# A change to a kernel

A Trainium2 kernel in raw Bass. Each change is traced through the code before it is run; then its result is given, and at the end why.

## The inputs

From the reference program:

~~~python
kernel_name = 'mk_sandwich_d1_jaxref_r4_cb061b'
_drawn_inputs = setup_inputs
def setup_inputs(seed: int=0):
    np.random.seed(seed)
    _w = jnp.asarray
    def _L0_attn_setup():
        import jax, jax.numpy as jnp
        import numpy as np
        import math
        DIM = 256
        HEADS = 16
        HEAD_DIM = DIM // HEADS
        B, N = (1, 1024)
        key = jax.random.key(seed)
        k1, k2, k3, k4 = jax.random.split(key, 4)
        content = jax.random.normal(k1, (B, N, DIM), dtype=jnp.float32)
        Wq = jnp.eye(DIM, dtype=jnp.float32) + 0.02 * jax.random.normal(k2, (DIM, DIM), dtype=jnp.float32)
        Wk = jnp.eye(DIM, dtype=jnp.float32) + 0.02 * jax.random.normal(k3, (DIM, DIM), dtype=jnp.float32)
        Wv = jnp.eye(DIM, dtype=jnp.float32) + 0.02 * jax.random.normal(k4, (DIM, DIM), dtype=jnp.float32)
        return {'content': content, 'Wq': Wq, 'Wk': Wk, 'Wv': Wv}
    _L0_attn_in = _L0_attn_setup()
    def _L0_ffn_setup():
        import jax, jax.numpy as jnp
        import numpy as np
        B, S, D = (4, 512, 256)
        E, K = (8, 2)
        DFF = 4 * D
        key = jax.random.key(seed)
        k1, k2, k3, k4 = jax.random.split(key, 4)
        x = jax.random.normal(k1, (B, S, D), dtype=jnp.float32)
        router_w = jax.random.normal(k2, (D, E), dtype=jnp.float32) * (1.0 / np.sqrt(D))
        w_fc = jax.random.normal(k3, (E, D, DFF), dtype=jnp.float32) * (1.0 / np.sqrt(D))
        w_proj = jax.random.normal(k4, (E, DFF, D), dtype=jnp.float32) * (1.0 / np.sqrt(DFF))
        return {'x': x, 'router_w': router_w, 'w_fc': w_fc, 'w_proj': w_proj}
    _L0_ffn_in = _L0_ffn_setup()
    _d = {'L0_attn_content': _L0_attn_in['content'], 'L0_attn_Wq': _L0_attn_in['Wq'], 'L0_attn_Wk': _L0_attn_in['Wk'], 'L0_attn_Wv': _L0_attn_in['Wv'], 'L0_ffn_router_w': _L0_ffn_in['router_w'], 'L0_ffn_w_fc': _L0_ffn_in['w_fc'], 'L0_ffn_w_proj': _L0_ffn_in['w_proj']}
    _x0 = _d['L0_attn_content']
    _d['L0_attn_content'] = jax.random.normal(jax.random.fold_in(jax.random.key(seed), 1), (4, 1024, 256), dtype=_x0.dtype)
    del _x0
    return _d
def setup_inputs(seed=0):
    import zlib
    import numpy as np
    out = dict(_drawn_inputs(seed))
    spreads = {}
    factors = {}
    for name, (base, spread) in spreads.items():
        noise = np.random.default_rng([zlib.crc32(name.encode()), seed]).standard_normal(out[name].shape)
        drawn = base * np.exp(spread * noise) if base else spread * noise
        out[name] = jnp.asarray(drawn.astype(out[name].dtype))
    for name, factor in factors.items():
        out[name] = (out[name] * factor).astype(out[name].dtype)
    return out
~~~

## The kernel

This version passes the check below. Parts that the changes do not touch are left out, as marked.

~~~python
import concourse.bass as bass
from concourse import mybir
from contextlib import ExitStack
def sandwich(nc, x_d, wq_d, wk_d, wv_d, router_d, wfc_d, wproj_d, out_d):
    F32, BF16, I32, U32 = mybir.dt.float32, mybir.dt.bfloat16, mybir.dt.int32, mybir.dt.uint32
    ACT = mybir.ActivationFunctionType
    ALU = mybir.AluOpType
    AX = mybir.AxisListType
    ds = bass.ds
    P = 128
    NB, N, D = x_d.shape
    H, DH = 16, D // 16
    KC = D // P
    QT = N // P
    NH = NB * H
    TT = NB * QT
    E, _, FF = wfc_d.shape
    FC = FF // P
    TOPK = 2
    NT = TT * TOPK + E - 1
    REG = NB * N + P
    CT = 512
    TPC = CT // P
    CPB = N // CT
    TERMS = 6
    SROWS = TERMS * DH
    Q_SCALE = DH ** -0.5
    EPS = 1e-5
    WSTEP = KC * FF
    assert WSTEP == FC * D and CPB == 2 and N == 1024
    qk_d = nc.dram_tensor("qk_parts", [2, 3, NB * D, N], BF16, kind="Internal").ap()
    xs_d = nc.dram_tensor("expert_in", [E * REG, D], F32, kind="Internal").ap()
    ys_d = nc.dram_tensor("expert_out", [NT * P, D], F32, kind="Internal").ap()
# ... lines 34 to 36 left out
    with ctx:
        def sb(name, shape, dt=F32):
            return ctx.enter_context(nc.sbuf_tensor(name, shape, dt))
        def sem(name):
            return ctx.enter_context(nc.semaphore(name))
# ... lines 42 to 45 left out
        KB = 256
        GH = 4
        NSL = 3
        VW = DH + 1
        GQK = GH * 2 * KB
# ... lines 51 to 54 left out
        qs = [sl[:, 0:GQK].bitcast(BF16).rearrange("p (h n) -> p h n", h=GH) for sl in slots]
        ks = [sl[:, GQK:2 * GQK].bitcast(BF16).rearrange("p (h n) -> p h n", h=GH) for sl in slots]
        NET = 4
# ... lines 58 to 81 left out
        resid = [pb[:, o + s * CT:o + (s + 1) * CT] for s in range(2)]
        ident = sb("ident", [P, P])
        stats = sb("stats", [P, 2, TPC, 6])
        mv = sb("mv", [P, 2, TPC, 2])
        std = sb("std", [P, 2, TPC])
        rstd = sb("rstd", [P, 2, TPC])
        negmax = sb("negmax", [P, 2, QT])
        vone = sb("vone", [P, VW])
        rden = sb("rden", [P, QT, 4])
        mparts = sb("mparts", [P, 2, 3, QT], BF16)
        mres = sb("mres", [P, 2, QT])
        zero8 = sb("zero8", [P, QT])
        mT = sb("mT", [P, P], BF16)
        dmask = sb("dmask", [P, QT])
        identb = sb("identb", [P, P], BF16)
        warm = sb("warm", [P, 2])
        pause = sb("pause", [P, 1])
        causal = sb("causal", [P, P])
        cst0 = sb("cst0", [P, 1])
        router = sb("router", [P, KC, E])
        rt = sb("rt", [P, N])
        po_sb = rt[:, 0:N]
        TE = TPC * E
# ... lines 105 to 143 left out
        NG = 8
        ym = yx_f if NB == 4 else pa
        o = 0
        def piece(n):
            nonlocal o
            o += n
            return ym[:, o - n:o]
# ... lines 151 to 156 left out
        ps = ctx.enter_context(nc.psum_tensor("ps", [P, 8, 512], F32))
        def bk(i):
            return ps[:, i, :]
# ... lines 160 to 173 left out
        s_p2 = sem("s_p2")
        s_p3 = sem("s_p3")
        s_st = [sem(f"s_st{g}") for g in range(4)]
        s_v = sem("s_v")
        s_ve = sem("s_ve")
        s_wfc = sem("s_wfc")
        s_ld = [sem(f"s_ld{i}") for i in range(NSL)]
        s_S = sem("s_S")
        s_max = sem("s_max")
        s_sp = sem("s_sp")
        s_mtp = sem("s_mtp")
        s_mtc = sem("s_mtc")
        s_ex = sem("s_ex")
        s_vc = sem("s_vc")
        s_ST = sem("s_ST")
        s_expB = sem("s_expB")
        s_mask = sem("s_mask")
        s_pv = sem("s_pv")
        s_poz = sem("s_poz")
        s_poc = sem("s_poc")
        s_T4 = sem("s_T4")
        s_rc = sem("s_rc")
        s_norm = sem("s_norm")
# ... lines 197 to 240 left out
        s_o = sem("s_o")
        s_out = [sem(f"s_out{i}") for i in range(NG)]
        s_warm = sem("s_warm")
        block = ctx.enter_context(nc.Block())
        U = GH * QT
        NGR = NH // GH
        MROW = 96
        MR = 3 * QT
        assert SROWS == MROW and N == 1024 and NGR == 16 and QT == 8
        S_ORDER = (0, 7, 6, 1, 2, 5, 4, 3)
        BURSTS = tuple((i, hf) for hf in range(2) for i in range(QT))
        NBU = len(BURSTS)
        NCH = NBU * GH
        LAG_M, LAG_E, LAG_B, LAG_P = 9, 10, 7, 2
        NPC = 2
        def diagonal(b):
            i, hf = BURSTS[b]
            return hf == i // 4
        def upper(b):
            i, hf = BURSTS[b]
            return min(max((i + 1) * P - hf * 512, 0), 512)
        NDG = sum(diagonal(b) for b in range(NBU))
        at_chunk = [U + LAG_B + U * c // NCH for c in range(NCH)]
        at_mask = [at_chunk[GH * b + GH - 1] for b in range(NBU)]
        at_piece = [at_mask[n // NPC] + LAG_P + n % NPC for n in range(NPC * NBU)]
        ends = [max(b for b in range(NBU) if BURSTS[b][1] == hf) for hf in range(2)]
        at_poc = [at_piece[NPC * b + NPC - 1] + 1 for b in ends]
        at_turn = [x + 2 for x in at_poc]
        at_norm = [x + 2 for x in at_turn]
        def segments(b, piece):
            up = upper(b)
            if up == 0:
                return [("v", 256 * piece, 256 * piece + 256)]
            if not diagonal(b):
                return [("n", 256 * piece, 256 * piece + 256)]
            masked = ("d", up - P, up)
            return {128: [[("n", 0, 128), masked], [("v", 128, 512)]],
                    256: [[("n", 0, 256), masked], [("v", 256, 512)]],
                    384: [[("n", 0, 384)], [("v", 384, 512), masked]],
                    512: [[("n", 0, 256)], [("n", 256, 512), masked]]}[up][piece]
        at_m = [QT * hl + LAG_M for hl in range(GH)]
        at_parts = [QT * hl + QT for hl in range(GH)]
        at_ex = [QT * hl + LAG_E for hl in range(GH)]
        AT_VH = U - 2
        def due(at, k):
            return [(n, x // U) for n, x in enumerate(at) if x % U == k]
        events = [(c, back) for k in range(U) for c, back in due(at_chunk, k)]
        assert len(events) % 2 == 0 and NCH % 2 == 0
        at_event = {c: n for n, (c, back) in enumerate(events)}
        def ebank(c):
            return 4 + at_event[c] % 2
        def live(p, back):
            return not isinstance(p, int) or 0 <= p - back < NGR
        def free_bank(pe, p, c):
            m, pp = at_event[c] - 2, p
            while True:
                if m < 0:
                    m, pp = m + len(events), pp - 1
                    if isinstance(pp, int) and pp < 0:
                        return
                cc, back = events[m]
                if not live(pp, back):
                    m -= 2
                    continue
                pe.wait_ge(s_expB, NCH * (pp - back) + cc + 1)
                return
        PV0 = [at_piece[NPC * (b + 1 - QT)] for b in ends]
        for hl, x in enumerate(at_m):
            hf = hl in (1, 2)
            assert all((x - y) % U < (PV0[hf] - y) % U for y in (at_norm[hf] + 1,))
        assert [x // U for x in at_norm] == [1, 2] and [x // U for x in PV0] == [1, 1]
        M_BANK = (6, 7, 7, 6)
        M_BEFORE_PV = (GH + 1, GH + 3)
        CRT, CRP = 5, 3
        NCONST = 26
        def wait_pos(eng, s, v):
            if isinstance(v, int) and v <= 0:
                return
            eng.wait_ge(s, v)
        def groups(eng, body):
            for p in range(NSL):
                body(p, p)
            with eng.Fori(0, (NGR - 1 - NSL) // NSL) as r:
                for u in range(NSL):
                    body(NSL * r + (NSL + u), u)
            for p in range(NGR - 1, NGR + 2):
                body(p, p % NSL)
        def chunk_steps(eng, step):
            for cc in range(CPB):
                step(0, cc, NB > 1 or cc + 1 < CPB)
            if NB > 2:
                with eng.Fori(1, NB - 1) as b:
                    for cc in range(CPB):
                        step(b, cc, True)
            if NB > 1:
                for cc in range(CPB):
                    step(NB - 1, cc, cc + 1 < CPB)
        @block.sync
        def _(sp):
# ... lines 340 to 344 left out
            def store_parts(b, cc):
                c = CPB * b + cc
                for g in range(4):
                    sp.wait_ge(s_p3, 4 * c + g + 1)
                    ty, cg = divmod(g, KC)
                    sp.dma_start(qk_d[ty, :, ds(b * D + cg * P, P), cc * CT:(cc + 1) * CT]
                                 .rearrange("s r t -> r s t"), parts[g]).then_inc(s_st[g], 16)
            def load_next(b, cc):
                sp.wait_ge(s_xt, KC * (CPB * b + cc + 1))
                sp.dma_start(xc[cc], x_t[:, ds((CPB * (b + 1) + cc) * TPC, TPC), :]).then_inc(s_x[cc], 16)
# ... lines 355 to 359 left out
            Q_TERMS, K_TERMS = (0, 1, 2, 0, 1, 0), (0, 0, 0, 1, 1, 2)
            def load_group(g, u):
                for ty, (dst, terms) in enumerate(((qs[u], Q_TERMS), (ks[u], K_TERMS))):
                    for r, part in enumerate(terms):
                        sp.dma_start(dst[r * DH:(r + 1) * DH, :, :],
                                     qk_d[ty, part, ds(g * (GH * DH), GH * DH), :].rearrange("(h d) n -> d h n", d=DH))\
                          .then_inc(s_ld[u], 16)
            for cc in range(CPB):
                store_parts(NB - 1, cc)
# ... lines 369 to 381 left out
            def load_wfc(c):
                sp.dma_start(wfc_s[:, c:c + 1, :], wfc_v[:, c:c + 1, :]).then_inc(s_wfc, 16)
            with sp.Fori(0, (NGR - 1 - NSL) // NSL) as r:
                for u in range(NSL):
                    sp.wait_ge(s_ST, NCH * (NSL * r + (u + 1)))
                    load_group(NSL * r + (NSL + u), u)
            sp.wait_ge(s_ST, NCH * (NGR - NSL))
            load_group(NGR - 1, (NGR - 1) % NSL)
            sp.wait_ge(s_pv, NBU * NGR)
            for c in range(E * KC):
                load_wfc(c)
# ... lines 393 to 400 left out
            def fetch(t, s):
                at = sp.value_load(row[0:1, ds(t, 1)], min_val=0, max_val=E * REG - P)
                sp.dma_start(xslot[s], xs_d[ds(at, P), :]).then_inc(s_xs[s], 16)
# ... lines 404 to 408 left out
            def store_tile(t, s):
                sp.wait_ge(s_yo, t + 1)
                sp.dma_start(ys_d[ds(t * P, P), :], yslot[s]).then_inc(s_ys[s], 16)
            def load_tile(t, s):
                sp.wait_ge(s_mt, t - 1)
                fetch(t, s)
            load_tile(2, 0)
            NL = (NT - 3) // 2
# ... lines 417 to 431 left out
        def _(pool):
# ... lines 433 to 474 left out
            def split(b, cc):
                for g in range(4):
                    n = 4 * (CPB * b + cc) + g
                    pool.wait_ge(s_p2, n + 1)
                    pool.tensor_tensor(parts[g][:, 2, :], resid[g % 2], parts[g][:, 1, :],
                                       ALU.subtract).then_inc(s_p3, 1)
# ... lines 481 to 484 left out
            def body(p, u):
                for k in range(U):
                    for hl, back in due(at_parts, k):
                        if not live(p, back):
                            continue
                        h, s = GH * (p - back) + hl, hl % 2
                        nm, parts_ = negmax[:, s, :], mparts[:, s]
                        pool.wait_ge(s_max, QT * h + QT)
                        wait_pos(pool, s_mtp, h - 1)
                        pool.tensor_tensor(parts_[:, 0, :], nm, zero8[:, :], ALU.add).then_inc(s_sp, 1)
                        pool.wait_ge(s_sp, 4 * h + 1)
                        pool.tensor_tensor(mres[:, s, :], nm, parts_[:, 0, :], ALU.subtract).then_inc(s_sp, 1)
                        pool.wait_ge(s_sp, 4 * h + 2)
                        pool.tensor_tensor(parts_[:, 1, :], mres[:, s, :], zero8[:, :], ALU.add).then_inc(s_sp, 1)
                        pool.wait_ge(s_sp, 4 * h + 3)
                        pool.tensor_tensor(parts_[:, 2, :], mres[:, s, :], parts_[:, 1, :],
                                           ALU.subtract).then_inc(s_sp, 1)
                    for hl, back in due(at_ex, k):
                        if not live(p, back):
                            continue
                        h = GH * (p - back) + hl
                        pool.wait_ge(s_mtc, h + 1)
                        pool.tensor_tensor(qs[(u - back) % NSL][MROW:MROW + MR, hl, :]
                                           .rearrange("p (i q) -> p i q", i=QT),
                                           mT[MROW:MROW + MR, :].unsqueeze(1).to_broadcast([MR, QT, P]),
                                           dmask[MROW:MROW + MR, :].unsqueeze(2).to_broadcast([MR, QT, P]),
                                           ALU.mult).then_inc(s_ex, 1)
                        pool.wait_ge(s_ex, h + 1)
                    if k == AT_VH and live(p, 0):
                        wait_pos(pool, s_pv, NBU * (p - 2))
                        pool.tensor_copy(vh[u][:, :, :, 0:DH].rearrange("p h i d -> p (h i) d"),
                                         v_sb[:, ds(p * (GH * QT * DH), GH * QT * DH)]
                                         .rearrange("p (i d) -> p i d", d=DH)).then_inc(s_vc, 1)
                        pool.wait_ge(s_vc, p + 1)
                    for b, back in due(at_mask, k):
                        if not live(p, back) or not diagonal(b):
                            continue
                        g = p - back
                        pool.wait_ge(s_expB, NCH * g + GH * (b + 1))
                        wait_pos(pool, s_pv, NBU * g + b - NET + 1)
                        q = upper(b) - P
                        pool.tensor_tensor(md_sb[b % NET], et_sb[b % NET][:, :, q:q + P], causal[:, :].unsqueeze(1).to_broadcast([P, GH, P]),
                                           ALU.mult).then_inc(s_mask, 1)
                        pool.wait_ge(s_mask, NDG * g + sum(diagonal(x) for x in range(b + 1)))
            groups(pool, body)
            pool.wait_ge(s_xin, 16)
            pool.wait_ge(s_norm, 2 * NGR)
            pool.memset(zero, 0.0).then_inc(s_zero, 1)
            def add_x1(g):
                pool.wait_ge(s_y2, g + 1)
                pool.tensor_tensor(x1[:, g * TPC:(g + 1) * TPC, :], x1[:, g * TPC:(g + 1) * TPC, :],
                                   yx[:, g * TPC:(g + 1) * TPC, :], ALU.add).then_inc(s_add, 1)
            def scatter(g):
                pool.wait_ge(s_x2, g + 1)
                pool.wait_ge(s_pos, g + 1)
                for t in range(g * TPC, (g + 1) * TPC):
                    for j in range(TOPK):
                        pool.indirect_dma_start(out=xs_d, in_=yx[:, t, :], in_offset=None,
                                                out_offset=bass.IndirectOffsetOnAxis(ap=pos_in[:, j, t:t + 1], axis=0))\
                            .then_inc(s_sc, 16)
            G = TT // TPC
# ... lines 546 to 562 left out
        def _(act):
            act.wait_ge(s_zero, 1)
            nc.scalar.activation(warm[:, 0:1], cst0[:, 0:1], ACT.Sqrt).then_inc(s_warm, 1)
            def root_c(n, s):
                act.wait_ge(s_var, n + 1)
                nc.scalar.activation(std[:, s, :], mv[:, s, :, 1], ACT.Sqrt).then_inc(s_std, 1)
            def copy_xn(n, s):
                act.wait_ge(s_xt, KC * n + 1)
                wait_pos(act, s_v, 2 * (n - 1))
                nc.scalar.copy(xnT[s][:, 0, :], bk(0)).then_inc(s_xta, 1)
            def project(b, cc, nxt):
                c = CPB * b + cc
                for g in range(4):
# ... lines 576 to 578 left out
                    wait_pos(act, s_st[g], 16 * c)
                    nc.scalar.mul(parts[g][:, 0, :], bk(2 + g), Q_SCALE if g < KC else 1.0).then_inc(s_p1, 1)
                if nxt:
                    copy_xn(c + 1, 1 - cc)
# ... lines 583 to 593 left out
            act.wait_ge(s_warm, 1)
            nc.scalar.activation(warm[:, 1:2], cst0[:, 0:1], ACT.Exp).then_inc(s_warm, 1)
            def body(p, u):
                for k in range(U):
                    for hl, back in due(at_m, k):
                        if not live(p, back):
                            continue
                        h = GH * (p - back) + hl
                        act.wait_ge(s_mtp, h + 1)
                        wait_pos(act, s_ex, h)
                        nc.scalar.copy(mT[MROW:MROW + MR, :],
                                       bk(M_BANK[hl])[MROW:MROW + MR, 0:P]).then_inc(s_mtc, 1)
                    for c, back in due(at_chunk, k):
                        if not live(p, back):
                            continue
                        g, (b, hl) = p - back, divmod(c, GH)
                        act.wait_ge(s_ST, NCH * g + c + 1)
                        wait_pos(act, s_pv, NBU * g + b - NET + 1)
                        nc.scalar.activation(et_sb[b % NET][:, hl, :], bk(ebank(c)), ACT.Exp).then_inc(s_expB, 1)
            groups(act, body)
            act.wait_ge(s_warm, 2)
            nc.scalar.activation(warm[:, 0:1], cst0[:, 0:1], ACT.Sqrt).then_inc(s_warm, 1)
            def root_y(g):
                act.wait_ge(s_vary, g + 1)
                nc.scalar.activation(std[:, 0, :], mv[:, 0, :, 1], ACT.Sqrt).then_inc(s_stdy, 1)
            def root_x(g):
                act.wait_ge(s_varx, g + 1)
                nc.scalar.activation(std[:, 1, :], mv[:, 1, :, 1], ACT.Sqrt).then_inc(s_stdx, 1)
            def copy_x2(g):
                for kc in range(KC):
                    act.wait_ge(s_x2t, KC * g + kc + 1)
                    nc.scalar.copy(x2T[:, kc, :], bk(kc)).then_inc(s_x2e, 1)
            G = TT // TPC
# ... lines 627 to 638 left out
            act.wait_ge(s_d2, TT // TPC)
            nc.scalar.activation(gtmp[:, :], gtmp[:, :], ACT.Exp).then_inc(s_ex2, 1)
            nc.scalar.activation(warm[:, 1:2], cst0[:, 0:1], ACT.Gelu).then_inc(s_warm, 1)
            def mix(t):
                for hf in range(2):
                    act.wait_ge(s_fc, 2 * t + hf + 1)
                    wait_pos(act, s_ht, 2 * t)
                    nc.scalar.activation(hid[:, hf * 512:(hf + 1) * 512], bk(1 + hf), ACT.Gelu).then_inc(s_ge, 1)
                act.wait_ge(s_ht, 2 * t + 1)
                wait_pos(act, s_pr, t)
                nc.scalar.copy(hidT[:, 0:4, :], bk(3).rearrange("p (c t) -> p c t", c=4)).then_inc(s_hea, 1)
# ... lines 650 to 660 left out
        def _(pe):
            pe.wait_ge(s_ident, 1)
            pe.wait_ge(s_w, 64)
            def turn(n, s):
                pe.wait_ge(s_xn, n + 1)
                for kc in range(KC):
                    wait_pos(pe, (s_xta, s_xtd)[kc], n)
                    for t in range(TPC):
                        ins = nc.tensor.transpose(bk(kc)[:, t * P:(t + 1) * P], xc[s][:, t, kc * P:(kc + 1) * P],
                                                  ident[:, :])
                    ins.then_inc(s_xt, 1)
# ... lines 672 to 687 left out
                        for kc in range(KC):
                            ins = nc.tensor.matmul(bk(6 + j)[:, t * D:(t + 1) * D],
                                                   xnT[cc][:, kc, (2 * j + t) * P:(2 * j + t + 1) * P],
                                                   wqkv[:, 2, kc, :], start=(kc == 0), stop=(kc == KC - 1))
                    ins.then_inc(s_v, 1)
            turn(0, 0)
            chunk_steps(pe, project)
            pe.wait_ge(s_res, 4 * NB * CPB)
            pe.wait_ge(s_ve, 2 * NB * CPB)
            def body(p, u):
                for k in range(U):
                    for b, back in due(at_turn, k):
                        if not live(p, back):
                            continue
                        pe.wait_ge(s_poc, 2 * (p - back) + b + 1)
                        for t in range(4):
                            ins = nc.tensor.transpose(bk(6 + b)[:, t * P:(t + 1) * P],
                                                      po_sb[:, (4 * b + t) * P:(4 * b + t + 1) * P], ident[:, :])
                        ins.then_inc(s_T4, 1)
                    if live(p, 0):
                        hl, i = k // QT, S_ORDER[k % QT]
                        if k == 0:
                            pe.wait_ge(s_ld[u], 16 * 2 * TERMS * ((p - u) // NSL + 1) if isinstance(p, int) else
                                       (16 * 2 * TERMS // NSL) * (p + (NSL - u)))
                        wait_pos(pe, s_max, U * p + k - 1)
                        for hf in range(2):
                            ins = nc.tensor.matmul(bk(2 * (k % 2) + hf), qs[u][0:SROWS, hl, i * P:(i + 1) * P],
                                                   ks[u][0:SROWS, hl, hf * 512:(hf + 1) * 512], start=True, stop=True)
                        ins.then_inc(s_S, 1)
                    for hl, back in due(at_m, k):
                        if not live(p, back):
                            continue
                        h = GH * (p - back) + hl
                        pe.wait_ge(s_sp, 4 * h + 4)
                        wait_pos(pe, s_norm, 2 * (p - 2) + M_BANK[hl] - 5 if not isinstance(p, int) or p >= 2 else 0)
                        nc.tensor.matmul(bk(M_BANK[hl])[MROW:MROW + MR, 0:P],
                                         mparts[:, hl % 2].rearrange("p s i -> p (s i)"), identb[:, :],
                                         start=True, stop=True).then_inc(s_mtp, 1)
                    for n, (c, back) in enumerate(due(at_chunk, k)):
                        if n == 1:
                            pieces(p, u, k)
                        if not live(p, back):
                            continue
                        g, (b, hl) = p - back, divmod(c, GH)
                        v, (i, hf) = (u - back) % NSL, BURSTS[b]
                        if b == 0:
                            pe.wait_ge(s_ex, GH * g + hl + 1)
                        free_bank(pe, p, c)
                        nc.tensor.matmul(bk(ebank(c)),
                                         ks[v][0:MROW + MR, hl, i * P:(i + 1) * P],
                                         qs[v][0:MROW + MR, hl, hf * 512:(hf + 1) * 512],
                                         start=True, stop=True).then_inc(s_ST, 1)
            def pieces(p, u, k):
                for n, back in due(at_piece, k):
                    if not live(p, back):
                        continue
                    b, piece = divmod(n, NPC)
                    g, v, (i, hf) = p - back, (u - back) % NSL, BURSTS[b]
                    et, out = et_sb[b % NET], bk(6 + hf)
                    if b == 0 and piece == 0:
                        pe.wait_ge(s_vc, g + 1)
                    if i == 0 and piece == 0:
                        wait_pos(pe, s_norm, 2 * (g - 1) + hf + 1)
                        pe.wait_ge(s_mtc, min(GH * g + M_BEFORE_PV[hf], NH) if isinstance(g, int) else
                                   GH * g + M_BEFORE_PV[hf])
                    if piece == 0:
                        pe.wait_ge(s_expB, NCH * g + GH * (b + 1))
                    for n, (kind, q0, q1) in enumerate(segments(b, piece)):
                        if kind == "d":
                            pe.wait_ge(s_mask, NDG * g + sum(diagonal(x) for x in range(b + 1)))
                        for hl in range(GH):
                            rows, lhs, rhs = {
                                "v": (VW, vh[v][:, hl, i, :], et[:, hl, q0:q1]),
                                "n": (VW, vone[:, :], et[:, hl, q0:q1]),
                                "d": (DH, vh[v][:, hl, i, 0:DH], md_sb[b % NET][:, hl, :])}[kind]
                            ins = nc.tensor.matmul(out[32 * hl:32 * hl + rows, q0:q1], lhs, rhs,
                                                   start=(i == 0 and piece == 0 and n == 0), stop=False, skip_group_check=True)
                    if piece == NPC - 1:
                        ins.then_inc(s_pv, 1)
            pe.wait_ge(s_poz, 1)
            pe.wait_ge(s_const, NCONST)
            groups(pe, body)
            pe.wait_ge(s_expB, NCH * NGR)
            pe.wait_ge(s_max, QT * NH)
            pe.wait_ge(s_norm, 2 * NGR)
            def route(g):
                pe.wait_ge(s_x2, g + 1)
                for kc in range(KC):
                    wait_pos(pe, s_x2e, KC * g + kc - 1)
# ... lines 777 to 788 left out
            def count(g):
                pe.wait_ge(s_oh, g + 1)
                wait_pos(pe, s_rp, CRP * (g - 1) + 1 if g else 0)
                nc.tensor.matmul(rank[:, g * TPC:(g + 1) * TPC, :], lower[:, :], oh_bf[:, g * TPC:(g + 1) * TPC, :],
                                 start=(g == 0), stop=False, skip_group_check=True)
                for t in range(g * TPC, (g + 1) * TPC):
                    ins = nc.tensor.matmul(rank[:, t + 1:TT + 1, :], ones[:, :],
                                           oh_bf[:, t, :].unsqueeze(1).to_broadcast([P, TT - t, E]),
                                           start=False, stop=(t == TT - 1), skip_group_check=True)
                ins.then_inc(s_rank, 1)
            G = TT // TPC
# ... lines 800 to 806 left out
            def transpose_x(t, s):
                pe.wait_ge(s_xs[s], 16 * (t // 2 + 1) if isinstance(t, int) else t * 8 + 8 * (2 - s))
                wait_pos(pe, s_me, t)
                for kc in range(KC):
                    ins = nc.tensor.transpose(bk(0)[:, kc * P:(kc + 1) * P], xslot[s][:, kc * P:(kc + 1) * P],
                                              ident[:, :])
                ins.then_inc(s_mt, 1)
            def first_product(t, off):
                pe.wait_ge(s_me, t + 1)
                for hf in range(2):
                    wait_pos(pe, s_ge, 2 * t + hf - 1)
                    for kc in range(KC):
                        ins = nc.tensor.matmul(bk(1 + hf), xsT[:, kc, :],
                                               wfc[:, ds(off + (kc * FF + hf * 512), 512)],
                                               start=(kc == 0), stop=(kc == KC - 1))
                    ins.then_inc(s_fc, 1)
            def transpose_h(t):
                for hf in range(2):
                    pe.wait_ge(s_ge, 2 * t + hf + 1)
                    wait_pos(pe, (s_hea, s_hed)[hf], t)
                    for c in range(4):
                        ins = nc.tensor.transpose(bk(3 + hf)[:, c * P:(c + 1) * P],
                                                  hid[:, (4 * hf + c) * P:(4 * hf + c + 1) * P], ident[:, :])
                    ins.then_inc(s_ht, 1)
            def second_product(t, s, off):
                wait_pos(pe, s_yo, t - 1)
                pe.wait_ge(s_hea, t + 1)
                for c in range(FC):
                    if c == FC // 2:
                        pe.wait_ge(s_hed, t + 1)
                    ins = nc.tensor.matmul(bk(5 + s)[:, 0:D], hidT[:, c, :], arena[:, ds(off + c * D, D)],
                                           start=(c == 0), stop=(c == FC - 1))
                ins.then_inc(s_pr, 1)
            def expert(t):
                return pe.value_load(tab[0:1, ds(t, 1)], min_val=0, max_val=(E - 1) * WSTEP)
            def step(t, s, first=False, last=False):
                if not first:
                    transpose_h(t - 1)
                if not last:
                    first_product(t, expert(t))
                    if not (isinstance(t, int) and t == NT - 1):
                        transpose_x(t + 1, 1 - s)
                if not first:
                    second_product(t - 1, 1 - s, expert(t - 1))
# ... lines 851 to 863 left out
        def _(dve):
            def ln_stats(src, s, n, s_chain, chain0, s_out_):
                for t in range(n):
                    nc.vector.bn_stats(stats[:, s, t, :], src[t]).then_inc(s_chain, 1)
                dve.wait_ge(s_chain, chain0 + n)
                nc.vector.memset(pause[:, :], 0.0)
                for t in range(n):
                    nc.vector.bn_aggr(mv[:, s, t, :], stats[:, s, t, :]).then_inc(s_chain, 1)
                dve.wait_ge(s_chain, chain0 + 2 * n)
                nc.vector.tensor_scalar(mv[:, s, 0:n, 1], mv[:, s, 0:n, 1], EPS, None, ALU.add).then_inc(s_out_, 1)
            def ln_apply(dst, src, s, n, s_chain, chain1):
                nc.vector.reciprocal(rstd[:, s, 0:n], std[:, s, 0:n]).then_inc(s_chain, 1)
                dve.wait_ge(s_chain, chain1)
                for t in range(n):
                    ins = nc.vector.tensor_scalar(dst[t], src[t], mv[:, s, t, 0:1], rstd[:, s, t:t + 1],
                                                  ALU.subtract, ALU.mult)
                return ins
            CH = 2 * TPC + 1
            def stats_c(n, s, have):
                dve.wait_ge(s_x[s], have)
                ln_stats([xc[s][:, t, :] for t in range(TPC)], s, TPC, s_bn, CH * n, s_var)
            def apply_c(n, s):
                rows = [xc[s][:, t, :] for t in range(TPC)]
                dve.wait_ge(s_std, n + 1)
                ln_apply(rows, rows, s, TPC, s_bn, CH * (n + 1)).then_inc(s_xn, 1)
            def copy_xn(n, s):
                dve.wait_ge(s_xt, KC * (n + 1))
                wait_pos(dve, s_v, 2 * (n - 1))
                nc.vector.tensor_copy(xnT[s][:, 1, :], bk(1)).then_inc(s_xtd, 1)
# ... lines 893 to 915 left out
            def body(p, u):
                for k in range(U):
                    if live(p, 0):
                        hl, i = k // QT, S_ORDER[k % QT]
                        dve.wait_ge(s_S, U * p + k + 1)
                        if k % QT == 0:
                            wait_pos(dve, s_sp, 4 * (GH * p + hl - 1))
                        nc.vector.tensor_reduce(negmax[:, hl % 2, i:i + 1], ps[:, 2 * (k % 2):2 * (k % 2) + 2, :],
                                                AX.XY, ALU.max, negate=True).then_inc(s_max, 1)
                    for b, back in due(at_poc, k):
                        if not live(p, back):
                            continue
                        g = p - back
                        dve.wait_ge(s_pv, NBU * g + ends[b] + 1)
                        wait_pos(dve, s_T4, 2 * (g - 1) + b + 1)
                        nc.vector.tensor_copy(po_sb[:, b * 512:(b + 1) * 512], bk(6 + b)).then_inc(s_poc, 1)
                    for b, back in due(at_norm, k):
                        if not live(p, back):
                            continue
                        g = p - back
                        o4 = bk(6 + b).rearrange("p (i h r) -> p i h r", i=4, h=GH)
                        sl = slice(4 * b, 4 * b + 4)
                        dve.wait_ge(s_T4, 2 * g + b + 1)
                        nc.vector.reciprocal(rden[:, sl, :], o4[:, :, :, DH]).then_inc(s_rc, 1)
                        dve.wait_ge(s_rc, 2 * g + b + 1)
                        hh, bb = (GH * g) % H, (GH * g) // H
                        dst = yx[:, ds(bb * QT + 4 * b, 4), ds(hh * DH, GH * DH)]
                        nc.vector.tensor_tensor(dst.rearrange("p i (h d) -> p i h d", h=GH), o4[:, :, :, 0:DH],
                                                rden[:, sl, :].unsqueeze(3).to_broadcast([P, 4, GH, DH]),
                                                ALU.mult).then_inc(s_norm, 1)
            groups(dve, body)
            dve.wait_ge(s_norm, 2 * NGR)
            dve.wait_ge(s_xin, 16)
            G = TT // TPC
            def rows(buf, g):
                return [buf[:, ds(g * TPC + t, 1), :] for t in range(TPC)]
            def stats_y(g):
                ln_stats(rows(yx, g), 0, TPC, s_bny, CH * g, s_vary)
            def apply_y(g):
                dve.wait_ge(s_stdy, g + 1)
                ln_apply(rows(yx, g), rows(yx, g), 0, TPC, s_bny, CH * (g + 1)).then_inc(s_y2, 1)
            def stats_x(g):
                dve.wait_ge(s_add, g + 1)
                ln_stats(rows(x1, g), 1, TPC, s_bnx, CH * g, s_varx)
            def apply_x(g):
                dve.wait_ge(s_stdx, g + 1)
                ln_apply(rows(yx, g), rows(x1, g), 1, TPC, s_bnx, CH * (g + 1)).then_inc(s_x2, 1)
            rank = bk(3)[:, 0:(TT + 1) * E].rearrange("p (t e) -> p t e", e=E)
            def choose(g):
# ... lines 965 to 987 left out
                nc.vector.tensor_tensor(oh_bf[:, tiles, :], oh[:, 0, tiles, :], oh[:, 1, tiles, :],
                                        ALU.add).then_inc(s_oh, 1)
            def place(g):
                tiles, n = ds(g * TPC, TPC), CRP * g
                dve.wait_ge(s_rank, g + 1)
                nc.vector.tensor_tensor(slot_e, rank[:, tiles, :], region[:, :].unsqueeze(1).to_broadcast([P, TPC, E]),
                                        ALU.add).then_inc(s_rp, 1)
                dve.wait_ge(s_rp, n + 1)
                for j in range(TOPK):
# ... lines 997 to 1004 left out
            def group(g, third, fourth):
                stats_y(g)
                stats_x(g - 1)
                apply_y(g)
                apply_x(g - 1)
                if third:
                    choose(g - 2)
                if fourth:
                    place(g - 3)
# ... lines 1014 to 1029 left out
            def link(ins):
                n_r[0] += 1
                ins.then_inc(s_r, 1)
                dve.wait_ge(s_r, n_r[0])
# ... lines 1034 to 1075 left out
            def copy_x(t):
                dve.wait_ge(s_mt, t + 1)
                wait_pos(dve, s_fc, 2 * t)
                nc.vector.tensor_copy(xsT[:, :, :], bk(0)[:, 0:KC * P].rearrange("p (k t) -> p k t", k=KC))\
                  .then_inc(s_me, 1)
            def copy_h(t):
                dve.wait_ge(s_ht, 2 * t + 2)
                wait_pos(dve, s_pr, t)
                nc.vector.tensor_copy(hidT[:, 4:8, :], bk(4).rearrange("p (c t) -> p c t", c=4)).then_inc(s_hed, 1)
            def copy_y(t, s):
                dve.wait_ge(s_pr, t + 1)
                if not isinstance(t, int) or t >= 2:
                    dve.wait_ge(s_ys[s], 16 * (t // 2) if isinstance(t, int) else 8 * t - 8 * s)
                nc.vector.tensor_copy(yslot[s], bk(5 + s)[:, 0:D]).then_inc(s_yo, 1)
            def mix(t, s):
                if not isinstance(t, int) or t >= 1:
                    copy_h(t - 1)
                if not isinstance(t, int) or t < NT - 1:
                    copy_x(t + 1)
                if not isinstance(t, int) or t >= 1:
                    copy_y(t - 1, 1 - s)
# ... lines 1097 to 1147 left out
_INS = ['L0_attn_content', 'L0_attn_Wq', 'L0_attn_Wk', 'L0_attn_Wv', 'L0_ffn_router_w', 'L0_ffn_w_fc', 'L0_ffn_w_proj']
def kernel(**inputs):
# ... lines 1150 to 1155 left out
    for name in _INS:
        a = _np.ascontiguousarray(inputs[name])
        arrays[f"in_{name}"] = a
        args.append(nc.dram_tensor(f"in_{name}", a.shape, _mybir.dt.from_np(a.dtype), kind="ExternalInput").ap())
    shape = inputs[_INS[0]].shape
    args.append(nc.dram_tensor("out_0", shape, _mybir.dt.float32, kind="ExternalOutput").ap())
# ... lines 1162 to 1165 left out
~~~

## The check

Each version is built for the chip and then run in the instruction-level simulator with its race detector on. The run must end, and the outputs must be finite and agree with the reference within bounds. A version can fail by a data race, a semaphore race, a deadlock, NaN or inf, wrong values, a read of memory that it has not written, or a refusal by the build. The simulator fills memory that was never written with NaN and refuses most reads of bytes that still belong to an earlier tile. The race detector takes semaphore waits and drains, with what follows from them, as order. Queue order serves between TensorE's matmuls and transposes, except in the row-tile case below; on another engine it does not order a compute instruction's write after an earlier compute instruction's read, whatever the distance. It also counts as data races, when nothing orders them, two engines on one PSUM bank and 32-partition quadrant, reads included; two matmuls from different row tiles of one tiling mode into one bank and quadrant; and two Pool instructions in which different Q7 cores both read or both write the same 16 partitions, the cores being counted from each operand's start partition. A wait on an engine's compute instruction covers its earlier compute instructions. Most reads of SBUF or PSUM bytes last written under another tensor's name are refused, padding included.

## Change 1, to the kernel above

~~~diff
--- before.py
+++ after.py
@@ -88,6 +88,8 @@
         negmax = sb("negmax", [P, 2, QT])
         vone = sb("vone", [P, VW])
         rden = sb("rden", [P, QT, 4])
+        den_u = sb("den_u", [P, NSL, GH, QT // 2])
+        den_t = sb("den_t", [P, QT // 2, 4])
         mparts = sb("mparts", [P, 2, 3, QT], BF16)
         mres = sb("mres", [P, 2, QT])
         zero8 = sb("zero8", [P, QT])
@@ -180,6 +182,8 @@
         s_ld = [sem(f"s_ld{i}") for i in range(NSL)]
         s_S = sem("s_S")
         s_max = sem("s_max")
+        s_up = sem("s_up")
+        s_dt = sem("s_dt")
         s_sp = sem("s_sp")
         s_mtp = sem("s_mtp")
         s_mtc = sem("s_mtc")
@@ -247,11 +251,12 @@
         MROW = 96
         MR = 3 * QT
         assert SROWS == MROW and N == 1024 and NGR == 16 and QT == 8
-        S_ORDER = (0, 7, 6, 1, 2, 5, 4, 3)
-        BURSTS = tuple((i, hf) for hf in range(2) for i in range(QT))
+        HQ = QT // 2
+        S_ORDER = (0, 7, 1, 6, 2, 5, 3, 4)
+        BURSTS = tuple((i, 0) for i in range(HQ)) + tuple((i, 1) for i in range(QT))
         NBU = len(BURSTS)
         NCH = NBU * GH
-        LAG_M, LAG_E, LAG_B, LAG_P = 9, 10, 7, 2
+        LAG_M, LAG_E, LAG_B = 9, 10, 6
         NPC = 2
         def diagonal(b):
             i, hf = BURSTS[b]
@@ -260,9 +265,12 @@
             i, hf = BURSTS[b]
             return min(max((i + 1) * P - hf * 512, 0), 512)
         NDG = sum(diagonal(b) for b in range(NBU))
-        at_chunk = [U + LAG_B + U * c // NCH for c in range(NCH)]
+        CHUNKS_IN_4 = (0, 0, 1, 2, 2, 3)
+        PIECES_IN_4 = (4, 5, 7)
+        at_chunk = [U + LAG_B + 4 * (c // 6) + CHUNKS_IN_4[c % 6] for c in range(NCH)]
         at_mask = [at_chunk[GH * b + GH - 1] for b in range(NBU)]
-        at_piece = [at_mask[n // NPC] + LAG_P + n % NPC for n in range(NPC * NBU)]
+        at_piece = [U + LAG_B + 4 * (n // 3) + PIECES_IN_4[n % 3] for n in range(NPC * NBU)]
+        assert all(at_piece[NPC * b] >= at_mask[b] + 2 for b in range(NBU))
         ends = [max(b for b in range(NBU) if BURSTS[b][1] == hf) for hf in range(2)]
         at_poc = [at_piece[NPC * b + NPC - 1] + 1 for b in ends]
         at_turn = [x + 2 for x in at_poc]
@@ -304,13 +312,15 @@
                     continue
                 pe.wait_ge(s_expB, NCH * (pp - back) + cc + 1)
                 return
-        PV0 = [at_piece[NPC * (b + 1 - QT)] for b in ends]
+        begins = [min(b for b in range(NBU) if BURSTS[b][1] == hf) for hf in range(2)]
+        pv0 = [at_piece[NPC * b] for b in begins]
+        M_BANK = (6, 7, 6, 6)
+        M_BEFORE_PV = (GH + 1, GH + 2)
+        M_AFTER_NORM = (2, 2, 1, 2)
         for hl, x in enumerate(at_m):
-            hf = hl in (1, 2)
-            assert all((x - y) % U < (PV0[hf] - y) % U for y in (at_norm[hf] + 1,))
-        assert [x // U for x in at_norm] == [1, 2] and [x // U for x in PV0] == [1, 1]
-        M_BANK = (6, 7, 7, 6)
-        M_BEFORE_PV = (GH + 1, GH + 3)
+            hf = M_BANK[hl] - 6
+            assert 0 < (x - at_norm[hf]) % U < (pv0[hf] - at_norm[hf]) % U
+            assert M_AFTER_NORM[hl] == (at_norm[hf] + (x - at_norm[hf]) % U) // U
         CRT, CRP = 5, 3
         NCONST = 26
         def wait_pos(eng, s, v):
@@ -610,6 +620,14 @@
                         act.wait_ge(s_ST, NCH * g + c + 1)
                         wait_pos(act, s_pv, NBU * g + b - NET + 1)
                         nc.scalar.activation(et_sb[b % NET][:, hl, :], bk(ebank(c)), ACT.Exp).then_inc(s_expB, 1)
+                    if live(p, 0) and k % 2 == 1:
+                        hl, i = k // QT, S_ORDER[(k - 1) % QT]
+                        assert i < HQ
+                        act.wait_ge(s_max, U * p + k)
+                        if k == 1:
+                            wait_pos(act, s_dt, p - 2)
+                        nc.scalar.activation(bk(1), bk(1), ACT.Exp, bias=negmax[:, hl % 2, i:i + 1],
+                                             accum_out=den_u[:, u, hl, i:i + 1]).then_inc(s_up, 1)
             groups(act, body)
             act.wait_ge(s_warm, 2)
             nc.scalar.activation(warm[:, 0:1], cst0[:, 0:1], ACT.Sqrt).then_inc(s_warm, 1)
@@ -711,6 +729,8 @@
                                        (16 * 2 * TERMS // NSL) * (p + (NSL - u)))
                         wait_pos(pe, s_max, U * p + k - 1)
                         for hf in range(2):
+                            if hf == 1 and k % 2 == 0:
+                                wait_pos(pe, s_up, U // 2 * p + k // 2)
                             ins = nc.tensor.matmul(bk(2 * (k % 2) + hf), qs[u][0:SROWS, hl, i * P:(i + 1) * P],
                                                    ks[u][0:SROWS, hl, hf * 512:(hf + 1) * 512], start=True, stop=True)
                         ins.then_inc(s_S, 1)
@@ -719,7 +739,8 @@
                             continue
                         h = GH * (p - back) + hl
                         pe.wait_ge(s_sp, 4 * h + 4)
-                        wait_pos(pe, s_norm, 2 * (p - 2) + M_BANK[hl] - 5 if not isinstance(p, int) or p >= 2 else 0)
+                        past = p - M_AFTER_NORM[hl]
+                        wait_pos(pe, s_norm, 2 * past + M_BANK[hl] - 5 if not isinstance(p, int) or past >= 0 else 0)
                         nc.tensor.matmul(bk(M_BANK[hl])[MROW:MROW + MR, 0:P],
                                          mparts[:, hl % 2].rearrange("p s i -> p (s i)"), identb[:, :],
                                          start=True, stop=True).then_inc(s_mtp, 1)
@@ -932,11 +953,17 @@
                     for b, back in due(at_norm, k):
                         if not live(p, back):
                             continue
-                        g = p - back
+                        g, v = p - back, (u - back) % NSL
                         o4 = bk(6 + b).rearrange("p (i h r) -> p i h r", i=4, h=GH)
                         sl = slice(4 * b, 4 * b + 4)
                         dve.wait_ge(s_T4, 2 * g + b + 1)
-                        nc.vector.reciprocal(rden[:, sl, :], o4[:, :, :, DH]).then_inc(s_rc, 1)
+                        if b == 0:
+                            dve.wait_ge(s_up, U // 2 * (g + 1))
+                            nc.vector.tensor_tensor(den_t[:, :, :], o4[:, :, :, DH],
+                                                    den_u[:, v].rearrange("p h i -> p i h"), ALU.add).then_inc(s_dt, 1)
+                            dve.wait_ge(s_dt, g + 1)
+                        nc.vector.reciprocal(rden[:, sl, :], den_t[:, :, :] if b == 0 else o4[:, :, :, DH])\
+                          .then_inc(s_rc, 1)
                         dve.wait_ge(s_rc, 2 * g + b + 1)
                         hh, bb = (GH * g) % H, (GH * g) // H
                         dst = yx[:, ds(bb * QT + 4 * b, 4), ds(hh * DH, GH * DH)]
~~~

### Trace

1. Hunks in order.
 - Adds SBUF `den_u` [P,3,4,4] and `den_t` [P,4,4], 192 + 64 bytes per partition.
 - Adds semaphores `s_up` and `s_dt`.
 - `S_ORDER` becomes (0,7,1,6,2,5,3,4). `BURSTS` drops (4..7, 0), so NBU = 12 and NCH = 48. `LAG_B` becomes 6 and `LAG_P` goes.
 - `at_chunk` and `at_piece` come from tables of 4 steps.
 - `M_BANK`, `M_BEFORE_PV` and `M_AFTER_NORM` are new, with asserts.
 - ScalarE gains an in-place Exp on bank 1 with `accum_out` into `den_u`, incrementing `s_up`.
 - PE gains a wait on `s_up` before bank 1's matmul, and the `s_norm` wait of the M matmul changes.
 - DVE adds `den_u` to the half-0 denominators through `den_t`, with `s_dt`.

2. Schedule numbers. `at_chunk[c] = 38 + 4*(c//6) + (0,0,1,2,2,3)[c%6]`: c=0,1 at 38, c=2 at 39, c=3,4 at 40, c=5 at 41, c=18,19 at 50, c=20 at 51, c=21,22 at 52, c=47 at 69. The span 38..69 is exactly 32 steps, so modulo U no two blocks overlap. `len(events)` is 48, even.
 `at_piece`: n=0 at 42, 1 at 43, 2 at 45, 3 at 46, 4 at 47, 5 at 49, 6 at 50, 7 at 51, 8 at 53, 9 at 54, ..., 22 at 71, 23 at 73.
 `at_mask` is 40,42,45,48,50,53,56,58,61,64,66,69; first pieces are 42,45,47,50,53,55,58,61,63,66,69,71. Each is at least mask + 2, so that assert holds.

3. Bank asserts. `ends` = [3, 11], `at_poc` = [52,74], `at_turn` = [54,76], `at_norm` = [56,78], `pv0` = [42,53]. For hl=0 the distances are 17 < 18, and 73//32 = 2. For hl=1, 3 < 7 and 81//32 = 2. For hl=2, 1 < 18 and 57//32 = 1. For hl=3, 9 < 18 and 65//32 = 2. All match `M_AFTER_NORM`, so the build passes these lines.
 hl=2 and hl=3 now share bank 6. Is the copy of head h-1 done before M of head h? Pool's `at_ex` for h-1 waits `s_mtc` at h before it issues the parts of h, and M waits `s_sp, 4*h+4`. That chain orders them.
 `M_BEFORE_PV`: bank 6 opens at k=10 after hl=0's M at k=9 (count 4g+5), and bank 7 at k=21 after hl=1's at k=17 (count 4g+6). Both constants agree.

4. The new Exp on bank 1. Even positions of `S_ORDER` give i = 0,1,2,3, and an even k writes banks 0 and 1, so bank 1 holds keys 512..1023 for those queries. `act.wait_ge(s_max, U * p + k)` at odd k means that the reduction of step k-1 has finished, so `negmax` is written and DVE is off the bank. Step k's reduction is on banks 2 and 3.
 PE's next write of bank 1, at k+1, waits for `s_up` of 16p + (k+1)/2, which is exactly this Exp. Does a later reduction overwrite `negmax` under the bias read? DVE waits on `s_S`, which PE increments behind that `s_up` wait, so two heads later the read is finished.
 Operands: ScalarE may read and write fp32 PSUM, and the bias is a [P,1] in SBUF.

5. The denominator sum. `den_t` takes one PSUM input and one SBUF input, which is legal on VectorE. `s_up` at 16(g+1) covers all 16 accumulators of the group. Slot u is reused at p+3, and the wait `s_dt` at p-2 covers group p-3. The dropped bursts (4..7, 0) were all "n" segments, which through `vone` feed only the denominator, so the arithmetic replacement is sound.

6. Who issues the pieces? PE's body holds the only call:
 `for n, (c, back) in enumerate(due(at_chunk, k)):` / `if n == 1:` / `pieces(p, u, k)`.
 The call therefore happens only at a k for which two chunks are due. Before the change, 64 chunks over 32 steps gave two at every k. Now the counts over four steps are 2,1,2,1: offsets 0 and 2 from 38 have two chunks, while offsets 1 and 3 have one. No other printed line calls `pieces`, and the diff leaves this loop alone.

7. Which pieces survive? Piece offsets are 4, 5 and 7, that is 0, 1 and 3 modulo 4. Only offset 0 is a two-chunk step. So pieces n = 0, 3, 6, 9, 12, 15, 18, 21 are issued, and n = 1, 2, 4, 5, 7, 8, and so on never are. `due(at_piece, k)` matches k exactly, so nothing catches them up later. Sixteen of the 24 pieces per group are lost.

8. Effect on `s_pv`. The increment comes with `if piece == NPC - 1`, hence odd n: 3, 9, 15, 21. Group 0 gives 4 increments instead of 12: the first at 46, the second at 54.
 ScalarE waits `s_pv, NBU*g + b - NET + 1`. For g=0, b=4 (c=16..19) it needs 1, which n=3 supplies. For b=5, c=20 at time 51 (body p=1, k=19), it needs 2. Only n=9 at time 54 (p=1, k=22) supplies that.

9. Can PE reach k=22? At p=1, k=20 the S step writes bank 0, then, before hf=1, waits `s_up` at 16*1 + 10 = 26. The 26th Exp is ScalarE's at p=1, k=19, which stands in its program after the c=20 activation of the same k. ScalarE is held there on `s_pv >= 2`. PE runs its queue in program order, so piece n=9 is never issued.
 Even without the `s_up` wait, c=22 at k=20 would need c=20's exp through `free_bank`. The cycle is PE (`s_up` 26) → ScalarE (c=20, `s_pv` 2) → PE (piece 9).
 Could another instruction raise `s_pv`? The printed code increments it only in `pieces`.

10. Anything earlier? Before the stall, the first accumulation opens with n=0, whose `start` is set per quadrant. `et_sb[0]` is overwritten only after `s_pv` ≥ 1, which comes with n=3 and covers n=0. Half 0's evacuation at 52 needs `s_pv` 4 and is never reached, so no incomplete sum or NaN is read. Waits over heads and masks up to that point are met as traced. SBUF growth of 256 bytes is small. Two semaphores are added against the 256 on the core, of which some are reserved; the total cannot be formed from the printed lines.

11. Weighing. The arithmetic, bank reuse and new waits hold. The call of `pieces` under `n == 1` loses every piece at one-chunk steps, and the counts then close a wait cycle in the second body, on every schedule. Wrong sums would follow only if the run got past that point. The hidden parts (choose, combine, kernel, place, project, route) do not bear on this. The forecast is a deadlock at p=1, around k=19 to 20.

Verdict before the run: it deadlocks (chance of passing: 3 in 100).

### Result

The version deadlocked.

~~~text
DeadlockException: Deadlock detected!
simulate(): machine quiescent with 50 timeline(s) still parked — deadlock:
  core 0 I-11000: parked on SemWait { wait: SyncWait { sync_type: semaphore, id: 136, ant_name: Some("s_ST"), wait_mode: sem_ge_reg, wait_value: None, wait_reg: Some("SP_tmp_241") }, receive_overhead_ns: 0 }
  core 0 I-2520: parked on SemWait { wait: SyncWait { sync_type: semaphore, id: 139, ant_name: Some("s_pv"), wait_mode: sem_ge_imm, wait_value: Some(2), wait_reg: None }, receive_overhead_ns: 8 }
  core 0 I-4842: parked on SemWait { wait: SyncWait { sync_type: semaphore, id: 129, ant_name: Some("s_up"), wait_mode: sem_ge_imm, wait_value: Some(26), wait_reg: None }, receive_overhead_ns: 29 }
[cut]
~~~

## Trying a fix

Steps 6 to 9 hold. The parked s_pv >= 2 is ScalarE's wait for c=20, and s_up >= 26 is PE's at p=1, k=20. Every step has one or two due chunks, so the repair must call pieces exactly once at either count, keeping its place before the last chunk.

~~~diff
--- before.py
+++ after.py
@@ -746,5 +746,5 @@
                                          start=True, stop=True).then_inc(s_mtp, 1)
                     for n, (c, back) in enumerate(due(at_chunk, k)):
-                        if n == 1:
+                        if n == len(due(at_chunk, k)) - 1:
                             pieces(p, u, k)
                         if not live(p, back):
~~~

Each k now issues its due pieces once, so group 0 raises s_pv to 2 at time 46, before c=20 at 51; later buffer waits have similar room. Two-chunk steps keep their old order. The risks are faults the stall hid: evacuation, den_u and its accumulation, and waits in left-out lines. The recounted waits on banks 6 and 7, vh, rden and negmax hold, with NBU = 12 a multiple of NET, so a pass is likely. Chance of passing: 88 in 100.

The patched version passed the check.

The passing run confirms that the stall is gone and that neither the counts nor the faults feared in the forecast stop this check; it was not made on a chip. The patch cures the fault: pieces that were never issued now are, with no added wait and nothing of the change given up. At one-chunk steps the pieces precede that chunk. No other printed place calls `pieces`.

## Why change 1 failed

An increment placed in a queue behind a wait that needs it, directly or through other engines, never arrives, and neither does one whose instruction was never issued. The rule comes from the code. Before the change, 64 chunks over 32 steps made `n == 1` true once at every step, so the test was harmless. A chip would hang too (not run); the Trainium skill's page "Debugging Trainium Hangs" lists unsatisfiable semaphore waits as a cause.

The trace in hindsight. Step 6 decided it by finding the only call of `pieces` under `n == 1` and counting chunks per step; steps 7 to 9 turned that into the wait cycle and hold. The recount of `at_mask`, `at_piece`, the distances 17, 3, 1 and 9, and the lost pieces (16 of 24) agrees. Step 1 is wrong to call `M_BANK` and `M_BEFORE_PV` new: the diff moves them and gives them new values, and only `M_AFTER_NORM` is new. The verdict does not turn on that. The in-place Exp, the reuse of bank 6 by the M matmuls and the `den_u` sum were left as sound; the patched version keeps those lines and passes, which settles them for the check.

To carry over. When a change makes the number of events per step uneven, look for work nested in the loop over those events, especially under an index test such as `n == 1`. List the steps at which that work is due but the test never holds.
